# A change to a kernel

A Trainium2 kernel in raw Bass. Each change is traced through the code before it is run; then its result is given, and at the end why.

## The inputs

From the reference program:

~~~python
kernel_name = 'mk_gnn_resnorm_d2_gnn_r8_679d80'
~~~

The reference program's inputs, by name, type and shape:

~~~text
x: float32 [12500, 64]
src: int32 [400000]
dst: int32 [400000]
L0_gnn_W1: float32 [128, 128]
L0_gnn_b1: float32 [128]
L0_gnn_W2: float32 [128, 64]
L0_gnn_b2: float32 [64]
L1_gnn_W1: float32 [64, 64]
L1_gnn_b1: float32 [64]
L1_gnn_W2: float32 [64, 64]
L1_gnn_b2: float32 [64]
~~~

## The kernel

This version passes the check below. Parts that the changes do not touch are left out, as marked.

~~~python
import concourse.bass as bass
from concourse import mybir
from contextlib import ExitStack
P = 128
N_NODES, CH, HID = 12500, 64, 128
N_EDGES = 400000
NBLK = -(-N_NODES // P)
LAST = N_NODES - (NBLK - 1) * P
NC = NBLK * CH
LOGW = 12
W = 1 << LOGW
SORTED = P * W
NODE_BITS = 14
LOW = (1 << NODE_BITS) - 1
REAL = 0x20000000
PAD = 0x30000000
TILES = 16
NCH = -(-N_EDGES // (P * TILES))
NCH += NCH % 2
NT = NCH * TILES
HALF = TILES // 2
GROUPS = TILES // 4
CREDIT = 8
BIG = 1.5e38
PAD_VALUE = 2.0 ** -31
EPS = 1e-5
DB = 256
NDB = NBLK * P // DB
BUCKETS = NBLK * NDB
BCOLS = -(-BUCKETS // P)
MOST = P
MOST_SAME = 16
SB = 7
SRC_GROUP = 14
PARTS = [9, 9] + [8] * 10
SPLIT = 2048.0
PAIRS = NBLK // 2
PPI = 7
SIGNS = 8
def gnn(nc, x, src, dst, w1, b1, w2, b2, cw1, cb1, cw2, cb2, out):
    f32, bf16, i32, f16 = mybir.dt.float32, mybir.dt.bfloat16, mybir.dt.int32, mybir.dt.float16
    ALU, ACT, AX = mybir.AluOpType, mybir.ActivationFunctionType, mybir.AxisListType
    ctx = ExitStack()
    with ctx:
        def sb(name, shape, dt):
            return ctx.enter_context(nc.sbuf_tensor(name, shape, dt))
        def sem(name):
            return ctx.enter_context(nc.semaphore(name))
        def dram(name, shape, dt):
            return nc.dram_tensor(name, shape, dt, kind="Internal").ap()
        d_a = dram("table_a", (NBLK * P, HID), f32)
        d_b = dram("table_b", (NBLK * P, HID), f32)
        d_h = dram("table_h", (NBLK * P, CH), f32)
        d_keys = dram("sorted_keys", (SORTED // CH, CH), f32)
        d_sub = dram("sub_heads", (P, CH), f32)
        d_head = dram("heads", (P, 1), f32)
        d_last = dram("last_keys", (P, 1), f32)
        d_keep = dram("keep", (1, SORTED), bf16)
        d_pen = dram("penalty", (1, SORTED), bf16)
        d_rows = dram("scan_rows", (NT * P, CH), f32)
        d_count = dram("edge_counts", (NDB, P, NBLK * DB // 2), bf16)
        X = sb("X", [P, NC], f32)
        NE = N_EDGES // P
        EX = sb("EX", [P, NC], f32)
        HP = sb("HP", [P, NC], f32)
        arena = sb("arena", [P, 2 * W], f32)
        keyb = [arena[:, 0:W], arena[:, W:2 * W]]
        TMP = arena[:, 0:NC]
        U = sb("U", [P, 15872], f32)
        idx_lo = U[:, 0:NT].bitcast(i32)
        idx_hi = U[:, NT:2 * NT].bitcast(i32)
        at = 2 * NT
        msk_all = U[:, at:at + TILES * P].bitcast(bf16)
        msk = [msk_all[0:CH, k * TILES * P:(k + 1) * TILES * P] for k in range(2)]
        at += TILES * P
        keep = U[:, at:at + W // 2].bitcast(bf16)
        pen = U[:, at + W // 2:at + W].bitcast(bf16)
        vS = U[:, at:at + BCOLS * P // 2].bitcast(bf16)
        at += BCOLS * P // 2
        vD = U[:, at:at + BCOLS * P // 2].bitcast(bf16)
        at += BCOLS * P // 2
        one_s = U[:, at:at + 7 * P].bitcast(bf16).rearrange("p (j u n) -> p j u n", j=7, u=2)
        at += 7 * P
        one_d = U[:, at:at + 7 * DB].bitcast(bf16).rearrange("p (j u n) -> p j u n", j=7, u=2)
        assert at + 7 * DB <= 15872
        CT = max(PARTS) * SB * DB // 4
        ct = [U[:, k * CT:(k + 1) * CT].bitcast(mybir.dt.float8e4) for k in range(3)]
        ct_load = [U[:, k * CT:(k + 1) * CT].bitcast(bf16) for k in range(3)]
        ctile = arena[:, 0:7 * SRC_GROUP * DB // 4].bitcast(mybir.dt.float8e4).rearrange("p (g n) -> p g n", g=7)
        ctile_out = arena[:, 0:7 * SRC_GROUP * DB // 4].bitcast(bf16).rearrange("p (g n) -> p g n", g=7)
        parts = arena[:, 0:NC].bitcast(f16).rearrange("p (c n) -> p c n", n=P)
        room = sb("room", [P, 2 * TILES * CH], f32)
        outr = room[:, :].rearrange("p (k n) -> p k n", k=2)
        stage = room[:, 0:PPI * P]
        stageT = room[:, PPI * P:2 * PPI * P]
        sums = room[:, 0:2 * PPI * P]
        R = sb("R", [P, 2, 512], f32)
        S = sb("S", [CH, 2, 512], f32)
        stg = sb("stg", [P, 2, 2 * TILES], i32)
        ident = sb("ident", [P, P], f32)
        shift = sb("shift", [P, P], f32)
        wrap = sb("wrap", [P, P], f32)
        w_ab = sb("w_ab", [P, 4 * P], f32)
        w1b = sb("w1b", [P, HID], f32)
        w2s = sb("w2s", [HID, CH], f32)
        b1r = sb("b1r", [1, 4 * P], f32)
        ones1 = sb("ones1", [1, P], f32)
        b2b = sb("b2b", [P, CH], f32)
        w_cv = sb("w_cv", [P, 3 * P], f32)
        b_cv = sb("b_cv", [P, 3 * CH], f32)
        low_cv = sb("low_cv", [P, 3], f32)
        pcol = sb("pcol", [P, 1], i32)
        bit = sb("bit", [P, SIGNS], i32)
        sgn = sb("sgn", [P, SIGNS], f32)
        flip = sb("flip", [P, SIGNS], f32)
        qi = sb("qi", [P, NBLK], i32)
        q = qi[:, :].bitcast(f32)
        subh = sb("subh", [P, CH], f32)
        headb = sb("headb", [P, P], f32)
        prevk = sb("prevk", [P, 1], f32)
        prevh = sb("prevh", [P, 1], i32)
        r1 = sb("r1", [P, NBLK], f32)
        i1 = sb("i1", [P, NBLK], i32)
        i2 = sb("i2", [P, NBLK], i32)
        cle = sb("cle", [P, NBLK + 1], f32)
        cnt = sb("cnt", [P, NBLK], f32)
        some = sb("some", [P, NBLK], f32)
        endr = sb("endr", [P, NBLK], i32)
        e0 = sb("e0", [P, NBLK], i32)
        e1 = sb("e1", [P, NBLK], i32)
        e2 = sb("e2", [P, NBLK], i32)
        e3 = sb("e3", [P, NBLK], i32)
        dinv = sb("dinv", [P, NBLK], f32)
        deg = sb("deg", [P, NBLK], f32)
        e_deg = sb("e_deg", [P, NBLK], f32)
        qbi = sb("qbi", [P, BCOLS], i32)
        qb = qbi[:, :].bitcast(f32)
        bit_on = sb("bit_on", [P, 7, BCOLS], i32)
        iota_i = sb("iota_i", [P, DB], i32)
        iota_r = sb("iota_r", [P, DB], bf16)
        ones_b = sb("ones_b", [P, 1], bf16)
        ones_c = sb("ones_c", [P, 1], f32)
        zrow = sb("zrow", [1, P], bf16)
        orow = sb("orow", [1, 512], bf16)
        join = sb("join", [P, CH], f32)
        fl = sb("fl", [P, 4], f32)
        flag = sb("flag", [1, 1], i32)
        top = sb("top", [P, 1], f32)
        row1 = sb("row1", [1, P], f32)
        one1 = sb("one1", [1, 1], f32)
        expo = sb("expo", [P, 1], i32)
        scale = sb("scale", [P, 1], f32)
        unscale = sb("unscale", [P, 1], f32)
        mu = sb("mu", [P, NBLK], f32)
        sd = sb("sd", [P, NBLK], f32)
        ps = ctx.enter_context(nc.psum_tensor("ps", [P, 8, 512], f32))
        psf = ps[:, :, :].rearrange("p b n -> p (b n)")
        cleared, made, setup_done = sem("cleared"), sem("constants_made"), sem("setup_done")
        ld_x, ld_e, ld_w, ld_cw = sem("x_loaded"), sem("edges_loaded"), sem("weights_loaded"), sem("conv_weights_loaded")
        e_copied = sem("edges_copied")
        staged, t_turned, t_evac, t_proj, t_copied, t_stored = (sem(n) for n in (
            "nodes_staged", "nodes_turned", "turned_copied", "projected", "projection_copied", "tables_stored"))
        turn_in, turned, odd_copied = sem("keys_to_turn"), sem("keys_turned"), sem("odd_banks_copied")
        heads_ready, masks_ready = sem("heads_ready"), sem("masks_ready")
        keys_out, back_in, masks_out = sem("keys_stored"), sem("heads_loaded"), sem("masks_stored")
        rows1_chosen, rows2_chosen, counts_ready, shifted = (sem(n) for n in (
            "sub_head_rows_chosen", "key_rows_chosen", "counts_ready", "counts_shifted"))
        g_sub, g_key, order_done = sem("sub_heads_gathered"), sem("key_rows_gathered"), sem("order_done")
        gath = [[sem(f"message_rows_gathered_{k}_{h}") for h in range(2)] for k in range(2)]
        gath_cv = [[sem(f"feature_rows_gathered_{k}_{h}") for h in range(2)] for k in range(2)]
        staged_idx = sem("indices_staged")
        t_ready, relu_done, m_ready, scan_done, o_ready, out_copied, out_free = (sem(n) for n in (
            "messages_summed", "relu_done", "columns_ready", "scanned", "rows_turned", "rows_copied", "rows_stored"))
        msk_in = [sem("mask_loaded_0"), sem("mask_loaded_1")]
        outd = [sem("rows_out_0"), sem("rows_out_1")]
        h_staged = sem("conv_nodes_staged")
        g_end, h_ready, h_out = sem("ends_gathered"), sem("features_ready"), sem("features_stored")
        var_ready, deg_ready, rooted = sem("variance_ready"), sem("degree_ready"), sem("rooted")
        shifted_down, exped, sum_ready, logged, out_ready = (sem(n) for n in (
            "logits_shifted", "exponentiated", "sum_ready", "logarithm_done", "output_ready"))
        stored = sem("output_stored")
        flag_in, flag_ready = sem("overflows_found"), sem("path_chosen")
        starts_ready, g_pairs, b_shifted, b_turned, b_copied, b_ready = (sem(n) for n in (
            "bucket_rows_chosen", "bucket_rows_gathered", "buckets_aligned", "buckets_turned", "buckets_copied", "bucket_columns_ready"))
        cols_made = sem("bucket_numbers_made")
        hot_ready, count_ready, count_copied, count_free = (sem(n) for n in (
            "one_hots_ready", "counts_summed", "counts_copied", "counts_stored"))
        c_out = [sem(f"counts_out_{g}") for g in range(7)]
        deg_summed, degrees_done = sem("degrees_summed"), sem("degrees_done")
        top_ready, top_row, top_one, top_all = (sem(n) for n in (
            "partition_maxima", "maxima_turned", "maximum_found", "maximum_spread"))
        parts_ready, acc_ready, acc_copied, joined, sb_done = (sem(n) for n in (
            "parts_ready", "block_summed", "block_sums_copied", "block_joined", "block_done"))
        ct_in = [sem(f"counts_in_{k}") for k in range(3)]
        ct_used = sem("counts_used")
        passed = {e.engine: sem(f"passed_{n}") for n, e in (("sp", nc.sync), ("pool", nc.gpsimd), ("pe", nc.tensor), ("act", nc.scalar))}
        plan = [("both", L, 1 << d) for L in range(1, LOGW) for d in range(L - 1, -1, -1)]
        plan.append(("flip", LOGW, 0))
        plan += [("up", LOGW, 1 << d) for d in range(LOGW - 1, -1, -1)]
        for L in range(LOGW + 1, LOGW + 8):
            plan += [("flip", L, 0), ("turn", L, 0)]
            plan += [("up", L, 1 << d) for d in range(L - LOGW - 1, -1, -1)]
            plan.append(("turn", L, 0))
            plan += [("up", L, 1 << d) for d in range(LOGW - 1, -1, -1)]
        turn_from = [n % 2 for n, e in enumerate(plan) if e[0] == "turn"]
        KEY_BUF = len(plan) % 2
        NTURN = len(turn_from)
        TURNS = [0, NTURN + 1, 2 * NTURN + 1]
        QCOLS = [NBLK, BCOLS, NBLK]
        QUERIED = [0, NBLK, NBLK + BCOLS]
        STEPS = PAIRS // PPI
        by_tile = keyb[1 - KEY_BUF].rearrange("p (q f) -> p q f", q=P)
        def hold(eng, *waits):
            for signal, value in waits:
                eng.wait_ge(signal, value)
            eng.sem_inc(passed[eng.engine], 1)
        block = ctx.enter_context(nc.Block())
        @block.sync
        def _(sp):
            sp.wait_ge(cleared, 1)
            sp.dma_start(X[:, 0:(NBLK - 1) * CH].rearrange("p (c d) -> p c d", d=CH),
                         x[0:(NBLK - 1) * P, :].rearrange("(c p) d -> p c d", p=P)).then_inc(ld_x, 16)
            sp.dma_start(X[0:LAST, (NBLK - 1) * CH:NC], x[(NBLK - 1) * P:, :]).then_inc(ld_x, 16)
            for h in range(2):
                sp.dma_start(w_ab[h * CH:(h + 1) * CH, h * P:(h + 1) * P], w1[0:CH, :]).then_inc(ld_w, 16)
                sp.dma_start(w1b[h * CH:(h + 1) * CH, :], w1[CH:2 * CH, :]).then_inc(ld_w, 16)
                sp.dma_start(b1r[0:1, h * P:(h + 1) * P], b1[None, :]).then_inc(ld_w, 16)
            sp.dma_start(w2s[:], w2).then_inc(ld_w, 16)
            sp.dma_start(b2b[:], b2.partition_broadcast(P)).then_inc(ld_w, 16)
            for k, (w, b) in enumerate(((cw1, cb1), (cw1, cb1), (cw2, cb2))):
                for h in range(2):
                    sp.dma_start(w_cv[h * CH:(h + 1) * CH, k * P + h * CH:k * P + (h + 1) * CH], w).then_inc(ld_cw, 16)
                sp.dma_start(b_cv[:, k * CH:(k + 1) * CH], b.partition_broadcast(P)).then_inc(ld_cw, 16)
            def load_edges():
                for n, e in enumerate((src, dst)):
                    sp.dma_start(EX[:, n * NE:(n + 1) * NE], e.rearrange("(p w) -> p w", p=P).bitcast(f32)).then_inc(ld_e, 16)
            load_edges()
            A_v = d_a.rearrange("(k c p) d -> k p c d", p=P, c=2 * PPI)
            B_v = d_b.rearrange("(k c p) d -> k p c d", p=P, c=2 * PPI)
            nA = 2 * PPI * HID
            with sp.Fori(0, STEPS, 1) as k:
                for n, table in enumerate((A_v, B_v)):
                    sp.wait_ge(t_copied, k * 2 + (n + 1))
                    sp.dma_start(table[bass.ds(k, 1)].rearrange("o p c d -> (o p) c d"),
                                 HP[:, n * nA:(n + 1) * nA].rearrange("p (c d) -> p c d", d=HID)).then_inc(t_stored, 16)
            def sort_io(k):
                sp.wait_ge(heads_ready, k + 1)
                sp.dma_start(d_keys.rearrange("(p a) b -> p (a b)", p=P), keyb[KEY_BUF]).then_inc(keys_out, 16)
                sp.dma_start(d_sub, subh[:]).then_inc(keys_out, 16)
                sp.dma_start(d_head, subh[:, 0:1]).then_inc(keys_out, 16)
                sp.dma_start(d_last, keyb[KEY_BUF][:, W - 1:W]).then_inc(keys_out, 16)
                sp.wait_ge(keys_out, k * 64 + 64)
                sp.dma_start(headb[:], d_head.rearrange("p o -> (p o)").partition_broadcast(P)).then_inc(back_in, 16)
                if k == 1:
                    later = d_keys.rearrange("a b -> (a b)")[MOST_SAME:MOST_SAME + (P - 1) * W]
                    sp.dma_start(keyb[1 - KEY_BUF][0:P - 1, :], later.rearrange("(p w) -> p w", w=W)).then_inc(back_in, 16)
                else:
                    sp.dma_start(prevk[1:P, :], d_last[0:P - 1, :]).then_inc(back_in, 16)
                    sp.wait_ge(masks_ready, k // 2 + 1)
                    rows, t = (d_pen, pen) if k == 0 else (d_keep, keep)
                    sp.dma_start(rows.rearrange("o (p w) -> (o p) w", p=P), t).then_inc(masks_out, 16)
                    sp.wait_ge(masks_out, k // 2 * 16 + 16)
            sort_io(0)
            sp.wait_ge(order_done, 1)
            load_edges()
            sort_io(1)
            sp.sem_inc(count_free, CREDIT)
            with sp.Fori(0, NDB, 1) as d:
                for g in range(7):
                    hold(sp, (count_copied, d * 49 + (g * 7 + 7 + CREDIT)))
                    half = SRC_GROUP * DB // 2
                    sp.dma_start(d_count[bass.ds(d, 1), :, g * half:(g + 1) * half].rearrange("o p n -> (o p) n"),
                                 ctile_out[:, g, :]).then_inc(c_out[g], 16)
                    if g:
                        sp.wait_ge(c_out[g - 1], d * 16 + 16)
                        sp.sem_inc(count_free, 1)
                sp.wait_ge(c_out[6], d * 16 + 16)
                sp.sem_inc(count_free, 1)
            def pass_io(mask_row, chunks_before):
                def load(c, k):
                    cols = mask_row[bass.ds(c * (TILES * P), TILES * P)]
                    sp.dma_start(msk[k], cols.partition_broadcast(CH)).then_inc(msk_in[k], 16)
                load(0, 0)
                load(1, 1)
                rows = d_rows.rearrange("(c p k) d -> c p (k d)", p=P, k=TILES)
                with sp.Fori(0, NCH // 2, 1) as i:
                    for k in range(2):
                        c = i * 2 + k
                        g = (chunks_before + c) * GROUPS
                        sp.wait_ge(scan_done, g + (CREDIT + GROUPS))
                        load(c + 2, k)
                        if k == 1:
                            sp.wait_ge(outd[0], (chunks_before + c + 1) * 8)
                            sp.sem_inc(out_free, 1)
                        sp.wait_ge(out_copied, g + (CREDIT + GROUPS))
                        sp.dma_start(rows[bass.ds(c, 1)].rearrange("o p n -> (o p) n"), outr[:, k, :]).then_inc(outd[k], 16)
                    sp.wait_ge(outd[1], (i * 2 + (chunks_before + 2)) * 8)
                    sp.sem_inc(out_free, 1)
                landed = (chunks_before + NCH) * 8 + (chunks_before + NCH) // NCH * 16
                if isinstance(landed, int):
                    sp.wait_ge(msk_in[0], landed)
                    sp.wait_ge(msk_in[1], landed)
                else:
                    hold(sp, (msk_in[0], landed), (msk_in[1], landed))
            sp.sem_inc(out_free, CREDIT)
            pass_io(d_pen[0, :], 0)
            sp.wait_ge(flag_ready, 1)
            general = sp.value_load(flag[0:1, 0:1])
            with sp.If(general > 0):
                load_edges()
                sort_io(2)
                with sp.Fori(0, 3, 1) as r:
                    sp.wait_ge(h_ready, r + 1)
                    sp.dma_start(d_h.rearrange("(c p) d -> p c d", p=P),
                                 HP[:, :].rearrange("p (c d) -> p c d", d=CH)).then_inc(h_out, 16)
                    pass_io(d_keep[0, :], (r + 1) * NCH)
            with sp.Else():
                sp.wait_ge(degrees_done, 1)
                NP = len(PARTS)
                with sp.Fori(0, 3, 1) as r, sp.Fori(0, NDB // SB, 1) as nb:
                    n = r * SB + nb
                    for a, width in enumerate(PARTS):
                        s0 = sum(PARTS[:a])
                        sp.wait_ge(ct_used, n * NP + (a - 2 + CREDIT))
                        row = d_count[bass.ds(nb * SB, SB), :, s0 * DB // 2:(s0 + width) * DB // 2]
                        sp.dma_start(ct_load[a % 3][:, 0:SB * width * DB // 2].rearrange("p (d n) -> p d n", d=SB),
                                     row.rearrange("d p n -> p d n")).then_inc(ct_in[a % 3], 16)
            sp.wait_ge(stored, 32)
        @block.gpsimd
        def _(pool):
            pool.wait_ge(cleared, 1)
            nc.gpsimd.iota(pcol[:], [[0, 1]], base=0, channel_multiplier=1).then_inc(made, 1)
            nc.gpsimd.iota(qi[:], [[P, NBLK]], base=0, channel_multiplier=1).then_inc(made, 1)
            nc.gpsimd.iota(qbi[:], [[P, BCOLS]], base=0, channel_multiplier=1).then_inc(made, 1)
            nc.gpsimd.iota(iota_i[:], [[1, DB]], base=0, channel_multiplier=0).then_inc(made, 1)
            for t, base, step in ((ident, 0, -1), (shift, 1, -1)):
                nc.gpsimd.affine_select(out=t[:], in_=t[:], compare_op=ALU.not_equal, fill=1.0, base=base,
                                        pattern=[[step, P]], channel_multiplier=1).then_inc(made, 1)
            nc.gpsimd.affine_select(out=wrap[:], in_=wrap[:], compare_op=ALU.not_equal, fill=1.0, base=-(P - 1),
                                    pattern=[[P, P]], channel_multiplier=1).then_inc(made, 1)
            for half, fill in ((0, 1.0), (1, 1.0 / SPLIT)):
                pool.wait_ge(made, 7 + half)
                nc.gpsimd.affine_select(out=join[:], in_=join[:], compare_op=ALU.not_equal, fill=fill, base=-half * CH,
                                        pattern=[[-1, CH]], channel_multiplier=1).then_inc(made, 1)
            def gather(dst, table, index, signal):
                nc.gpsimd.indirect_dma_start(dst, None, table, bass.IndirectOffsetOnAxis(ap=index, axis=0)).then_inc(signal, 16)
            def search_rows(k):
                pool.wait_ge(rows1_chosen, k + 1)
                pool.wait_ge(keys_out, k * 64 + 64)
                for c in range(QCOLS[k]):
                    gather(HP[:, c * CH:(c + 1) * CH], d_sub, i1[:, c:c + 1], g_sub)
                pool.wait_ge(rows2_chosen, k + 1)
                for c in range(QCOLS[k]):
                    gather(HP[:, c * CH:(c + 1) * CH], d_keys, i2[:, c:c + 1], g_key)
            pool.wait_ge(t_stored, 32 * STEPS)
            search_rows(0)
            search_rows(1)
            key_rows = d_keys.rearrange("(a t) b -> a (t b)", t=2)
            for h in range(2):
                pool.wait_ge(starts_ready, h + 1)
                for c in range(BCOLS // 2):
                    for n, index in enumerate((i1, i2)):
                        o = c * 2 * P + n * P
                        gather(EX[:, o:o + P], key_rows, index[:, h * BCOLS // 2 + c:h * BCOLS // 2 + c + 1], g_pairs)
            pool.wait_ge(cols_made, 1)
            nc.gpsimd.iota(EX[:, 0:BCOLS * P].bitcast(i32), [[1, BCOLS * P]], base=REAL >> 15,
                           channel_multiplier=0).then_inc(cols_made, 1)
            def pass_gather(chunks_before, lots, width, per):
                with pool.Fori(0, NCH // 2, 1) as i:
                    for k in range(2):
                        c = i * 2 + k
                        used = t_ready if lots == 2 else m_ready
                        pool.wait_ge(used, (chunks_before + c) * GROUPS + (CREDIT - GROUPS))
                        for n in range(lots):
                            lst = (idx_lo[:, bass.ds(c * TILES, TILES)], idx_hi[:, bass.ds(c * TILES, TILES)])[n] \
                                if lots == 2 else idx_lo[:, bass.ds(c * TILES, TILES)]
                            nc.gpsimd.tensor_copy(stg[:, k, n * TILES:(n + 1) * TILES], lst).then_inc(staged_idx, 1)
                        hold(pool, (staged_idx, c * lots + (lots if lots == 2 else per)))
                        for t in range(TILES):
                            for n in range(lots):
                                at = (k * lots + n) * TILES * width + t * width
                                gather(arena[:, at:at + width], ((d_b, d_a)[n] if lots == 2 else d_h),
                                       stg[:, k, n * TILES + t:n * TILES + t + 1],
                                       (gath if lots == 2 else gath_cv)[k][t // HALF])
            def ends(passes):
                stored_rows = passes * NCH + CREDIT
                if isinstance(stored_rows, int):
                    pool.wait_ge(out_free, stored_rows)
                else:
                    hold(pool, (out_free, stored_rows))
                for c in range(NBLK):
                    gather(EX[:, c * CH:(c + 1) * CH], d_rows, endr[:, c:c + 1], g_end)
            pool.wait_ge(order_done, 2)
            pass_gather(0, 2, HID, 0)
            ends(1)
            pool.wait_ge(flag_ready, 1)
            general = pool.value_load(flag[0:1, 0:1])
            with pool.If(general > 0):
                search_rows(2)
                pool.wait_ge(order_done, 3)
                with pool.Fori(0, 3, 1) as r:
                    hold(pool, (h_out, r * 16 + 16))
                    pass_gather((r + 1) * NCH, 1, CH, r * NCH + (2 * NCH + 1))
                    ends(r + 2)
            with pool.Else():
                pool.wait_ge(flag_ready, 1)
        @block.scalar
        def _(act):
            act.wait_ge(ld_x, 32)
            nA = 2 * PPI * HID
            with act.Fori(0, STEPS, 1) as k:
                nc.scalar.copy(stage[:], X[:, bass.ds(k * (PPI * P), PPI * P)]).then_inc(staged, 1)
                act.wait_ge(t_turned, k + 1)
                nc.scalar.copy(stageT[:], psf[:, 0:PPI * P]).then_inc(t_evac, 1)
                for h in range(2):
                    act.wait_ge(t_proj, k * 2 + (h + 1))
                    nc.scalar.copy(HP[:, h * nA:(h + 1) * nA], psf[:, h * 2048:h * 2048 + nA]).then_inc(t_copied, 1)
                act.wait_ge(t_stored, k * 32 + 32)
            def odd_banks(k):
                for n in range(NTURN + (k != 1)):
                    for b in range(1, 8, 2):
                        act.wait_ge(turned, 8 * (TURNS[k] + n) + b + 1)
                        if n < NTURN:
                            dst_cols = keyb[1 - turn_from[n]][:, b * 512:(b + 1) * 512]
                            nc.scalar.copy(dst_cols, ps[:, b, :]).then_inc(odd_copied, 1)
                        else:
                            dst_cols = by_tile[:, :, 4 * b:4 * b + 4]
                            nc.scalar.copy(dst_cols, ps[:, b, :].rearrange("p (j q) -> p q j", j=4)).then_inc(odd_copied, 1)
            odd_banks(0)
            odd_banks(1)
# ... lines 431 to 442 left out
            def copy_rows(c, k, g, before):
                G = (before + c) * GROUPS + g
                act.wait_ge(o_ready, G + (CREDIT + 1))
                if g == 0:
                    act.wait_ge(out_free, before + c + (CREDIT - 1))
                nc.scalar.copy(outr[:, k, g * 4 * CH:(g + 1) * 4 * CH], ps[:, 4 + g % 2, 0:4 * CH]).then_inc(out_copied, 1)
            act.sem_inc(relu_done, CREDIT)
            act.sem_inc(out_copied, CREDIT)
            with act.Fori(0, NCH // 2, 1) as i:
                for k in range(2):
                    c = i * 2 + k
                    for g in range(GROUPS + 2):
                        if g < GROUPS:
                            G = c * GROUPS + g
# ... lines 457 to 463 left out
            def copy_turned(r):
                with act.Fori(0, STEPS, 1) as k:
                    act.wait_ge(t_turned, r * STEPS + k + (STEPS + 1))
                    nc.scalar.copy(stageT[:], psf[:, 0:PPI * P]).then_inc(t_evac, 1)
# ... lines 468 to 499 left out
        def _(pe):
# ... lines 501 to 562 left out
            def sum_messages(c, k, g):
                G = c * GROUPS + g
                pe.wait_ge(relu_done, G + (CREDIT - 1))
                for t in range(4):
                    o = ps[:, g % 2, t * P:(t + 1) * P]
                    for n in range(2):
                        a = (k * 2 + n) * TILES * HID + (4 * g + t) * HID
                        last = nc.tensor.matmul(o, arena[:, a:a + HID], ident[:], start=n == 0, stop=n == 1)
                last.then_inc(t_ready, 1)
            def rows_back(c, g, before):
                G = (before + c) * GROUPS + g
                hold(pe, (scan_done, G + (CREDIT + 1)), (out_copied, G + (CREDIT - 1)))
                for t in range(4):
                    last = nc.tensor.transpose(ps[:, 4 + g % 2, t * CH:(t + 1) * CH], S[:, g % 2, t * P:(t + 1) * P],
                                               ident[0:CH, 0:CH])
                last.then_inc(o_ready, 1)
            with pe.Fori(0, NCH // 2, 1) as i:
                for k in range(2):
                    c = i * 2 + k
                    for g in range(GROUPS + 2):
# ... lines 583 to 586 left out
                        if 0 <= g - 1 < GROUPS:
                            G = c * GROUPS + g - 1
# ... lines 589 to 595 left out
            def project(r):
                with pe.Fori(0, STEPS, 1) as k:
                    pe.wait_ge(h_staged, r * STEPS + k + 1)
                    for j in range(PPI):
                        last = nc.tensor.transpose(psf[:, j * P:(j + 1) * P], stage[:, j * P:(j + 1) * P], ident[:])
                    last.then_inc(t_turned, 1)
                    pe.wait_ge(t_evac, r * STEPS + k + (STEPS + 1))
                    for j in range(PPI):
                        last = nc.tensor.matmul(psf[:, 1024 + j * P:1024 + (j + 1) * P], stageT[:, j * P:(j + 1) * P],
                                                w_cv[:, bass.ds(r * P, P)], start=True, stop=True)
                    last.then_inc(t_proj, 1)
            pe.wait_ge(flag_ready, 1)
            general = pe.value_load(flag[0:1, 0:1])
            with pe.If(general > 0):
                turns(2)
                pe.wait_ge(order_done, 3)
                with pe.Fori(0, 3, 1) as r:
                    project(r)
                    with pe.Fori(0, NCH // 2, 1) as i:
                        for k in range(2):
                            c = i * 2 + k
                            for g in range(GROUPS + 1):
                                if g in (0, GROUPS // 2):
                                    pe.wait_ge(gath_cv[k][g * 2 // GROUPS], (r * (NCH // 2) + i) * (16 * HALF) + 16 * HALF)
                                if g < GROUPS:
                                    G = ((r + 1) * NCH + c) * GROUPS + g
# ... lines 622 to 629 left out
            with pe.Else():
                pe.sem_inc(ct_used, CREDIT)
                BANKS = [(b * 512, min(512, SB * DB - b * 512)) for b in range(-(-SB * DB // 512))]
# ... lines 633 to 662 left out
        def _(dve):
            def bc_in(t, n=CH):
                return t[:, :, None].to_broadcast([P, NBLK, n])
            def bc_out(t):
                return t[:, None, :].to_broadcast([P, NBLK, CH])
            def nodes(t):
                return t[:, :].rearrange("p (c d) -> p c d", d=CH)
# ... lines 670 to 712 left out
            def pair_keys(k, upper, lower):
                key = kb_i[0]
                nc.vector.memset(key[:, NE:], PAD)
                dve.wait_ge(ld_e, k * 32 + 32)
                nc.vector.tensor_scalar(key[:, 0:NE], upper, NODE_BITS, REAL, ALU.logical_shift_left, ALU.bitwise_or)
                dve.drain()
                nc.vector.tensor_tensor(key[:, 0:NE], key[:, 0:NE], lower, ALU.bitwise_or)
                dve.drain()
# ... lines 721 to 738 left out
            def network(k):
                turn = 0
                for n, (kind, L, d) in enumerate(plan):
                    if kind == "turn":
                        for b in range(0, 8, 2):
                            dve.wait_ge(turned, 8 * (TURNS[k] + turn) + b + 1)
                            nc.vector.tensor_copy(keyb[(n + 1) % 2][:, b * 512:(b + 1) * 512], ps[:, b, :])
                        turn += 1
                        dve.wait_ge(odd_copied, 4 * (TURNS[k] + turn))
                    else:
                        last = network_step(kind, L, d, keyb[n % 2], keyb[(n + 1) % 2])
                        if n + 1 < len(plan) and plan[n + 1][0] == "turn":
                            last.then_inc(turn_in, 1)
                    dve.drain()
                nc.vector.tensor_copy(subh[:], keyb[KEY_BUF].rearrange("p (a b) -> p a b", b=CH)[:, :, 0]).then_inc(heads_ready, 1)
            def segments(k):
                ks, kf = keyb[KEY_BUF], kb_i[1 - KEY_BUF]
                nc.vector.tensor_scalar(kf, kb_i[KEY_BUF], NODE_BITS, None, ALU.logical_shift_right)
                dve.wait_ge(back_in, k * 32 + 32)
                nc.vector.tensor_scalar(prevh[:], prevk[:].bitcast(i32), NODE_BITS, None, ALU.logical_shift_right)
                dve.drain()
                nc.vector.tensor_tensor(keep[:, 1:W], kf[:, 1:W], kf[:, 0:W - 1], ALU.is_equal)
                nc.vector.tensor_tensor(keep[:, 0:1], kf[:, 0:1], prevh[:], ALU.is_equal).then_inc(turn_in, 1)
                dve.drain()
                nc.vector.tensor_scalar(pen[:, :], keep[:, :], 2 * BIG, -BIG, ALU.mult, ALU.add).then_inc(masks_ready, 1)
                for b in range(0, 8, 2):
                    dve.wait_ge(turned, 8 * (TURNS[k] + NTURN) + b + 1)
                    nc.vector.tensor_copy(by_tile[:, :, 4 * b:4 * b + 4], ps[:, b, :].rearrange("p (j q) -> p q j", j=4))
                dve.wait_ge(odd_copied, 4 * (TURNS[k] + NTURN + 1))
                dve.drain()
                nc.vector.tensor_scalar(idx_lo, kf[:, 0:NT], LOW, None, ALU.bitwise_and)
                nc.vector.tensor_scalar(idx_hi, kf[:, 0:NT], NODE_BITS, LOW, ALU.logical_shift_right, ALU.bitwise_and)
# ... lines 771 to 776 left out
                def bc(width):
                    return queries[:, :, None].to_broadcast([P, n, width])
# ... lines 779 to 840 left out
            dve.drain()
            nc.vector.tensor_scalar(fl[:, 1:2], fl[:, 1:2], float(MOST), None, ALU.is_gt)
            dve.drain()
            nc.vector.tensor_tensor(fl[:, 2:3], fl[:, 0:1], fl[:, 1:2], ALU.add).then_inc(flag_in, 1)
# ... lines 845 to 853 left out
            H = BCOLS // 2
# ... lines 855 to 858 left out
                bufs = [t[:, 0:H * 2 * P].rearrange("p (c n) -> p c n", n=2 * P) for t in (EX, HP)]
                left = 2 * P
                for n, bn in enumerate(range(6, -1, -1)):
                    a, b = bufs[n % 2], bufs[(n + 1) % 2]
                    left = P + (1 << bn) - 1
                    nc.vector.tensor_copy(b[:, :, 0:left], a[:, :, 0:left])
                    dve.drain()
                    mask = bit_on[:, bn, h * H:(h + 1) * H][:, :, None].to_broadcast([P, H, left])
                    moved = nc.vector.copy_predicated(b[:, :, 0:left], mask, a[:, :, (1 << bn):(1 << bn) + left])
                    if n == 6:
                        moved.then_inc(b_shifted, 1)
                    dve.drain()
                if h == 0:
                    dve.drain().then_inc(starts_ready, 1)
            dve.drain().then_inc(cols_made, 1)
            dve.wait_ge(b_copied, 2)
            NBC = BCOLS * P
            turned_keys, nums = arena[:, 0:NBC].bitcast(i32), HP[:, 0:NBC].bitcast(i32)
            nc.vector.tensor_scalar(nums, turned_keys, 8, P - 1, ALU.logical_shift_right, ALU.bitwise_and)
            dve.drain()
            nc.vector.tensor_copy(vS, nums)
            dve.drain()
            nc.vector.tensor_scalar(nums, turned_keys, 15, None, ALU.logical_shift_right)
            dve.wait_ge(cols_made, 2)
            dve.drain()
            nc.vector.tensor_tensor(EX[:, 0:NBC], nums, EX[:, 0:NBC].bitcast(i32), ALU.is_equal)
            dve.drain()
            nc.vector.tensor_scalar(nums, turned_keys, DB - 1, None, ALU.bitwise_and)
            dve.drain()
            nc.vector.scalar_tensor_tensor(HP[:, 0:NBC], nums, 1.0, EX[:, 0:NBC], ALU.add, ALU.mult)
            dve.drain()
            nc.vector.tensor_scalar(vD, HP[:, 0:NBC], -1.0, None, ALU.add).then_inc(b_ready, 1)
            dve.drain()
            with dve.Fori(0, NDB, 1) as d:
                for m in range(49):
                    dve.wait_ge(count_ready, d * 49 + (m + 1 + CREDIT - 7))
                    for u in range(2):
                        b = d * NBLK + (2 * m + u)
                        nc.vector.tensor_scalar(one_s[:, m % 7, u, :], iota_r[:, 0:P], vS[:, bass.ds(b, 1)], None, ALU.is_equal)
                        last = nc.vector.tensor_scalar(one_d[:, m % 7, u, :], iota_r[:], vD[:, bass.ds(b, 1)], None, ALU.is_equal)
                    last.then_inc(hot_ready, 1)
            dve.wait_ge(deg_summed, 1)
            nc.vector.tensor_copy(deg[:], ps[:, 7, 0:NBLK])
            dve.wait_ge(count_copied, NDB * 49 + CREDIT)
            dve.wait_ge(count_free, NDB * 7 + CREDIT)
            dve.drain().then_inc(order_done, 1)
            def scans(before, op0, op1):
                with dve.Fori(0, NCH // 2, 1) as i:
                    for k in range(2):
                        dve.wait_ge(msk_in[k], (i * 2 + before + 2) * 8 + before // NCH * 16)
                        for g in range(GROUPS):
                            G = (i * 2 + before + k) * GROUPS + g
                            dve.wait_ge(m_ready, G + (CREDIT + 1))
                            dve.wait_ge(o_ready, G + (CREDIT - 1))
                            dve.wait_ge(scan_done, G + CREDIT)
                            nc.vector.tensor_tensor_scan(S[:, g % 2, :], msk[k][:, g * 512:(g + 1) * 512],
                                                         ps[0:CH, 2 + g % 2, :], S[:, 1 - g % 2, 511:512],
                                                         op0, op1).then_inc(scan_done, 1)
            def layer_norm(t, n):
                tv = nodes(t)
                nc.vector.tensor_reduce(mu[:], tv, AX.X, ALU.add)
                dve.drain()
                nc.vector.tensor_scalar(mu[:], mu[:], 1.0 / CH, None, ALU.mult)
                dve.drain()
                nc.vector.tensor_tensor(tv, tv, bc_in(mu), ALU.subtract)
                dve.drain()
                nc.vector.tensor_tensor(TMP, t[:, :], t[:, :], ALU.mult)
                dve.drain()
                nc.vector.tensor_reduce(sd[:], nodes(TMP), AX.X, ALU.add)
                dve.drain()
                nc.vector.tensor_scalar(mu[:], sd[:], 1.0 / CH, EPS, ALU.mult, ALU.add).then_inc(var_ready, 1)
                dve.wait_ge(rooted, n)
                nc.vector.reciprocal(mu[:], sd[:])
                dve.drain()
                return nc.vector.tensor_tensor(tv, tv, bc_in(mu), ALU.mult)
            dve.sem_inc(scan_done, CREDIT)
            scans(0, ALU.min, ALU.max)
            dve.wait_ge(g_end, 16 * NBLK)
            nc.vector.tensor_tensor(nodes(EX), nodes(EX), bc_out(b2b), ALU.add)
            dve.drain()
            nc.vector.tensor_tensor(TMP, EX[:], EX[:], ALU.subtract)
            nc.vector.memset(HP[:], 0.0)
            dve.drain()
            nc.vector.tensor_scalar(TMP, TMP, 0.0, None, ALU.is_equal)
            dve.drain()
            nc.vector.tensor_tensor(nodes(TMP), nodes(TMP), bc_in(some), ALU.mult)
            dve.drain()
            nc.vector.copy_predicated(HP[:], TMP.bitcast(i32), EX[:])
            dve.drain()
            nc.vector.tensor_tensor(X[:], X[:], HP[:], ALU.add)
            dve.drain()
            layer_norm(X, 1)
            dve.drain()
            nc.vector.tensor_copy(EX[:], X[:])
            dve.drain()
            n2 = 2 * PPI
            def inverse_roots(degrees):
                nc.vector.tensor_scalar(e_deg[:], degrees[:], 1.0, 1e-12, ALU.add, ALU.max).then_inc(deg_ready, 1)
                dve.wait_ge(rooted, 2)
                nc.vector.reciprocal(dinv[:], dinv[:])
                dve.drain()
            def project(r):
                with dve.Fori(0, STEPS, 1) as k:
                    nc.vector.tensor_copy(stage[:], EX[:, bass.ds(k * (PPI * P), PPI * P)]).then_inc(h_staged, 1)
                    dve.wait_ge(t_proj, r * STEPS + k + (2 * STEPS + 1))
                    nc.vector.tensor_tensor(HP[:, bass.ds(k * (PPI * P), PPI * P)].rearrange("p (c d) -> p c d", d=CH),
                                            psf[:, 1024:1024 + PPI * P].rearrange("p (c d) -> p c d", d=CH),
                                            dinv[:, bass.ds(k * n2, n2)][:, :, None].to_broadcast([P, n2, CH]),
                                            ALU.mult)
                    dve.drain()
            def out_of(r, t, tv, n, inv):
                nc.vector.tensor_tensor(tv, tv, inv, ALU.mult)
                dve.drain()
                nc.vector.tensor_tensor(tv, tv, b_cv[:, bass.ds(r * CH, CH)][:, None, :].to_broadcast([P, n, CH]), ALU.add)
                dve.drain()
                nc.vector.tensor_scalar(t, t, low_cv[:, bass.ds(r, 1)], None, ALU.max)
                dve.drain()
            dve.wait_ge(flag_ready, 1)
            general = dve.value_load(flag[0:1, 0:1])
            with dve.If(general > 0):
                pair_keys(2, e_dst, e_src)
                network(2)
                segments(2)
                search(2, q, ALU.is_le)
                ends(2)
                nc.vector.tensor_copy(EX[:], X[:])
                inverse_roots(cnt)
                with dve.Fori(0, 3, 1) as r:
                    project(r)
                    dve.drain().then_inc(h_ready, 1)
                    scans((r + 1) * NCH, ALU.mult, ALU.add)
                    dve.wait_ge(g_end, r * (16 * NBLK) + 32 * NBLK)
                    nc.vector.tensor_tensor(nodes(EX), nodes(EX), bc_in(some), ALU.mult)
                    dve.drain()
                    nc.vector.tensor_tensor(EX[:], EX[:], HP[:], ALU.add)
                    dve.drain()
                    out_of(r, EX[:], nodes(EX), NBLK, bc_in(dinv))
            with dve.Else():
                inverse_roots(deg)
                dve.sem_inc(sb_done, CREDIT)
                dve.drain().then_inc(degrees_done, 1)
                with dve.Fori(0, 3, 1) as r:
                    project(r)
                    nc.vector.tensor_reduce(top[:], HP[:], AX.X, ALU.max, apply_absolute_value=True).then_inc(top_ready, 1)
                    dve.wait_ge(top_row, r + 1)
                    nc.vector.tensor_reduce(one1[:], ps[0:1, 4, 0:P], AX.X, ALU.max).then_inc(top_one, 1)
                    dve.wait_ge(top_all, r + 1)
                    nc.vector.tensor_scalar(top[:], ps[:, 4, 0:1], 2.0 ** -100, None, ALU.max)
                    dve.drain()
                    nc.vector.tensor_scalar(expo[:], top[:].bitcast(i32), 0x7F800000, None, ALU.bitwise_and)
                    dve.drain()
                    nc.vector.tensor_scalar(scale[:].bitcast(i32), expo[:], -1.0, float((2 * 127 + 13) << 23), ALU.mult, ALU.add)
                    nc.vector.tensor_scalar(unscale[:].bitcast(i32), expo[:], float(-(13 << 23)), None, ALU.add)
                    dve.drain()
                    nc.vector.tensor_scalar(EX[:], HP[:], scale[:], None, ALU.mult)
                    dve.drain()
                    nc.vector.tensor_copy(parts[:, :, 0:CH], nodes(EX))
                    dve.drain()
                    nc.vector.tensor_tensor(nodes(EX), nodes(EX), parts[:, :, 0:CH], ALU.subtract)
                    dve.drain()
                    nc.vector.tensor_scalar(parts[:, :, CH:P], nodes(EX), SPLIT, None, ALU.mult).then_inc(parts_ready, 1)
                    dve.drain()
                    with dve.Fori(0, NDB // SB, 1) as n:
                        dve.wait_ge(joined, r * SB + n + 1)
                        wide = SB * DB // P
                        o = EX[:, bass.ds(n * (wide * CH), wide * CH)]
                        ov = o.rearrange("p (c d) -> p c d", d=CH)
                        nc.vector.scalar_tensor_tensor(o, psf[:, 2048:2048 + wide * CH], unscale[:],
                                                       HP[:, bass.ds(n * (wide * CH), wide * CH)], ALU.mult,
                                                       ALU.add).then_inc(sb_done, 1)
                        dve.drain()
                        out_of(r, o, ov, wide, dinv[:, bass.ds(n * wide, wide)][:, :, None].to_broadcast([P, wide, CH]))
            nc.vector.tensor_reduce(mu[:], nodes(EX), AX.X, ALU.max)
            dve.drain()
            nc.vector.tensor_tensor(nodes(EX), nodes(EX), bc_in(mu), ALU.subtract).then_inc(shifted_down, 1)
            dve.wait_ge(exped, 1)
            nc.vector.tensor_reduce(sd[:], nodes(TMP), AX.X, ALU.add).then_inc(sum_ready, 1)
            dve.wait_ge(logged, 1)
            nc.vector.tensor_tensor(nodes(EX), nodes(EX), bc_in(mu), ALU.subtract)
            dve.drain()
            nc.vector.tensor_tensor(X[:], X[:], EX[:], ALU.add)
            dve.drain()
            layer_norm(X, 3).then_inc(out_ready, 1)
_INS = ['x', 'src', 'dst', 'L0_gnn_W1', 'L0_gnn_b1', 'L0_gnn_W2', 'L0_gnn_b2',
        'L1_gnn_W1', 'L1_gnn_b1', 'L1_gnn_W2', 'L1_gnn_b2']
_OUTS = [((N_NODES, CH), 'float32')]
def kernel(**inputs):
    import numpy as _np
    import concourse.bacc as _bacc
    from concourse import mybir as _mybir
    from concourse.bass_utils import run_bass_kernel_spmd as _run
    nc = _bacc.Bacc("TRN2", target_bir_lowering=False, num_devices=1)
    arrays, args = {}, []
    for name in _INS:
        a = _np.ascontiguousarray(inputs[name])
        arrays[f"in_{name}_dram"] = a
        args.append(nc.dram_tensor(f"in_{name}_dram", a.shape, _mybir.dt.from_np(a.dtype), kind="ExternalInput").ap())
    for i, (shape, dtype) in enumerate(_OUTS):
        dt = _mybir.dt.from_np(_np.dtype(dtype))
        args.append(nc.dram_tensor(f"out_{i}_dram", shape, dt, kind="ExternalOutput").ap())
    gnn(nc, *args)
    r = _run(nc, [arrays], core_ids=[0])
    return r.results[0]["out_0_dram"]
~~~

## The check

Each version is built for the chip and then run in the instruction-level simulator with its race detector on. The run must end, and the outputs must be finite and agree with the reference within bounds. A version can fail by a data race, a semaphore race, a deadlock, NaN or inf, wrong values, a read of memory that it has not written, or a refusal by the build. The simulator fills memory that was never written with NaN and refuses most reads of bytes that still belong to an earlier tile.

## Change 1, to the kernel above

~~~diff
--- before.py
+++ after.py
@@ -28,7 +28,7 @@
 NDB = NBLK * P // DB
 BUCKETS = NBLK * NDB
 BCOLS = -(-BUCKETS // P)
-MOST = P
+MOST = 1
 MOST_SAME = 16
 SB = 7
 SRC_GROUP = 14
~~~

### Trace

1. The diff has one hunk: `MOST = P` becomes `MOST = 1`, so 128 becomes 1. The only printed use is `nc.vector.tensor_scalar(fl[:, 1:2], fl[:, 1:2], float(MOST), None, ALU.is_gt)`. No buffer, shape, PSUM bank or semaphore count printed here depends on it. It touches `fl`, then `flag`, then the branch each engine takes.

2. Which branch runs? NBLK = ceil(12500/128) = 98, NDB = 98*128/256 = 49, BUCKETS = 98*49 = 4802. The mean is 400000/4802, about 83 edges a bucket. The lines that fill `fl[:, 1:2]` are left out; by the names (`overflows_found`, compared with MOST) it holds a maximum bucket size. With limit 128 a random graph stays below; with limit 1 about 83 > 1 holds, so `fl[:, 2:3]`, the sum of the two flags, is positive. All engines read the same `flag`, so `general > 0` is taken everywhere: SP, Pool, PE and DVE agree on the branch.

3. Do the counts of the general branch close? `sort_io(2)`: `keys_out` waits for 2*64+64 = 192, three calls of four DMAs at 16, which agrees. `back_in` gets 32 per call and `segments(2)` waits for 96, which agrees. `masks_ready` waits for 2//2+1 = 2, the second `segments` call, and `masks_out` for 32. `load_edges` runs a third time, so `ld_e` reaches 96, and `pair_keys(2, ...)` waits for 2*32+32 = 96. No deadlock appears in these.

4. Mask counts for r = 0: `landed` for `pass_io(d_keep, NCH)` is (196+196)*8 + 2*16 = 3168. Each pass loads each slot 1+98 times at 16, or 1584; two passes give 3168. This closes. `scans(NCH, ...)` waits at i = 0 for (196+2)*8 + 16 = 1600 = 1584 + 16, its first new mask. For r = 2, i = 97: (194+588+2)*8 + 3*16 = 6320, against 3*1584 + 98*16 = 6320. It closes too.

5. Now the bytes of `EX`. In the general branch SP begins with `load_edges()`, a DMA into `EX[:, n * NE:(n + 1) * NE]`, NE = 3125, hence columns 0 to 6249. What does SP wait for first? `pass_io(d_pen[0, :], 0)`, whose last waits are on `outd[1]` and `msk_in`, then `sp.wait_ge(flag_ready, 1)`, then a `value_load`. Nothing else stands before the DMA.

6. Who else uses `EX` at that time? Pool `ends(1)` gathers 98 slices into `EX` once `out_free` reaches 196+8, the increment SP makes at the end of `pass_io`. DVE waits `g_end` 16*98, adds `b2b` into `EX`, predicates from `EX`, runs `layer_norm(X, 1)`, and writes `nc.vector.tensor_copy(EX[:], X[:])` over all 6272 columns. SP waits for neither `g_end` nor any later DVE signal.

7. Could `flag_ready` be the missing order? Its increment is in lines left out. It can be tested from the DVE side: after `var_ready` inside `layer_norm`, the printed DVE stream is reciprocal, multiply, drain, `tensor_copy(EX[:], X[:])`, drain, then `dve.wait_ge(flag_ready, 1)`. No `then_inc` stands on the copy or on that drain. So no engine can raise `flag_ready` because the copy has finished. DVE's next signals come after that wait, inside the branch. Whatever the hidden lines do, SP's edge DMA has no edge from the DVE copy.

8. Does the order exist the other way, DMA before copy? DVE's wait on `ld_e` 96 is in `pair_keys`, after the copy. The two writes of `EX` are therefore unordered. The Trainium skill's DMA page says the ordering a kernel author has is the completion semaphore, and its overview says engines are independent apart from semaphores. In the old version the Else branch loads counts into `U` on SP instead, and never writes `EX` there, so the hole was not reached.

9. Consequence if undetected: should the edges land first, the gathers and the copy overwrite them, and `pair_keys(2, e_dst, e_src)` would sort node features as edge keys (the definitions of `e_dst` and `e_src` are left out). Wrong values come only after the race.

10. The later `nc.vector.tensor_copy(EX[:], X[:])` after `ends(2)` restores the features, but does nothing for the earlier collision.

11. Weighing: counts in the general branch close where checked; the unsynchronised `load_edges` into `EX` against DVE's copy (and probably Pool's gathers) holds on every schedule. The forecast is a data race on `EX`, met before any wrong result. The remaining doubt is what the left-out lines put into `fl`.

Verdict before the run: it fails with a data race (chance of passing: 13 in 100).

### Result

The version failed with a data race.

~~~text
RaceCondition: Single-core race (core 0)
WRITE(EX) without proper synchronization with prior op WRITE(EX) that updates ends_gathered to 16, but this WRITE only waited on ends_gathered >= 0. Both are SDMA packets (numbered per (queue, engine) ring, over the whole run, in the order their producers registered them): prior is packets on SWDGE queue 0 (qPoolDynamic) engines 0,1,2,3,4,5,6,7,8,9,10,11,12,13,14,15 (#6620 on engine 0); current is packets on HWDGE queue of SP (qSPDynamicHW) engines 0,1,2,3,4,5,6,7,8,9,10,11,12,13,14,15 (#787 on engine 0): different DMA queues, and nothing but a waited semaphore orders packets across queues. Re [cut]
Prior Instruction I-1837 :  PL DMACopy out=[dt.float32@EX_set:[[6272, 128], [1, 64]]] in=[dt.float32@scan_rows_set:[[64, 401408], [1, 64]], dt.int32@endr_set:[[98, 128], [1, 1]], R[Pool_last_index_1835]] queue=qPoolDynamic mode=Copy oob_is_err=True cce_op=AluOpType.bypass single_packet=False ant_dge_precooked=False  update:S[ends_gathered]+=16
Current Instruction I-271 :  SP DMACopy out=[dt.float32@EX_set:[[6272, 128], [1, 3125]]] in=[dt.float32@in_src_dram_set:[[3125, 128], [1, 3125]]] queue=qSPDynamicHW mode=Copy oob_is_err=True cce_op=AluOpType.bypass single_packet=False ant_dge_precooked=True  update:S[edges_loaded]+=16
~~~

## Trying a fix

Steps 5 to 8 found this: I-271 is SP's `load_edges()` write of `EX` in the general branch, and I-1837 is Pool's `ends(1)` gather; SP waited on ends_gathered >= 0. A repair needs one signal after DVE's copy, which already follows `g_end`. The message is cut after "Re".

~~~diff
--- before.py
+++ after.py
@@ -308,4 +308,5 @@
             general = sp.value_load(flag[0:1, 0:1])
             with sp.If(general > 0):
+                sp.wait_ge(degrees_done, 1)
                 load_edges()
                 sort_io(2)
@@ -977,4 +978,5 @@
             general = dve.value_load(flag[0:1, 0:1])
             with dve.If(general > 0):
+                dve.drain().then_inc(degrees_done, 1)
                 pair_keys(2, e_dst, e_src)
                 network(2)
~~~

DVE reaches its new drain after `g_end` 1568 and the copy into `EX`, so SP's edge DMA now follows both. Only one branch runs, so `degrees_done` still rises once, and DVE signals before it waits for `ld_e` 96, so no cycle arises. The printed sort, mask and pass counts close. The remaining risk is the left-out ACT, PE and search lines of a branch that the first fault kept from running to its end. Chance of passing: 77 in 100.

The patched version passed the check.

The run confirms that the race on `EX` is gone and that the general branch runs to its end with values within bounds; the patched version was not run on a chip. The patch cures the fault. It gives up only an early edge load, whose buffer `EX` was not yet free. Whether left-out lines also use `degrees_done` was not visible; the pass shows no conflict here. The two hunks were tested together.

## Why change 1 failed

What protected these lines before the change was the branch: the passing kernel takes `Else`, where SP loads counts into `U` and leaves `EX` alone.

The rule is in the Trainium skill's DMA page: the ordering a kernel author has is the completion semaphore; as the message puts it, "nothing but a waited semaphore orders packets across queues". A chip would be harmed: the gathers or DVE's copy can overwrite the edges, and `pair_keys(2, ...)` can find `ld_e` already met (wrong values, not run).

The trace in hindsight. Steps 5 and 6 decided it, and they hold. The message names the Pool gathers, which step 11 calls only "probably"; the DVE copy that steps 7 and 8 follow lacks the same order, and in the patched version the signal on `degrees_done` covers both. The recounts hold: 4802 buckets, about 83 edges each, 3168, 1600 and 6320. Step 2 rested on left-out lines for `fl`; the result settles that the general branch ran. Step 7 left the increment of `flag_ready` unseen; the message settles that it did not order the gathers before the load.

To carry over. When a changed threshold sends a kernel down a branch it did not take before, check that a DMA of that branch into a reused buffer is ordered after the DMAs and engine instructions that may still write or read that buffer.
